# A change to a kernel

A Trainium2 kernel in Tile for eight cores. Each change is traced through the code before it is run; then its result is given, and at the end why.

## The inputs

From the reference program:

~~~python
kernel_name = 'mk_xattn_ffn_d1_seqx_r4_90013c'
~~~

The reference program's inputs, by name, type and shape, before any split over the cores:

~~~text
x: bfloat16 [4, 512, 512]
fside_BxS2xS2_0: bfloat16 [4, 512, 512]
ctx_1024: bfloat16 [4, 512, 256]
L0_ffn_gate_w: bfloat16 [8, 512]
L0_ffn_w1: bfloat16 [8, 512, 2048]
L0_ffn_b1: bfloat16 [8, 2048]
L0_ffn_w2: bfloat16 [8, 2048, 512]
L0_ffn_b2: bfloat16 [8, 512]
~~~

## The kernel

This version passes the check below.

~~~python
import concourse.bass as bass
import concourse.tile as tile
from concourse import mybir
from concourse.libnrt import CoreAddress, get_dma_mask_from_physical
from concourse.libnrt_rust import logical_to_physical_core_id
BF = mybir.dt.bfloat16
F16 = mybir.dt.float16
F32 = mybir.dt.float32
U32 = mybir.dt.uint32
U16 = mybir.dt.uint16
ALU = mybir.AluOpType
ACTF = mybir.ActivationFunctionType
AX = mybir.AxisListType
RND = 1536.0
EPS = 1e-6
LN_EPS = 1e-5
QMAX = 127.0
GROUPS = [list(range(8))]
PRE = 512
def input_shard_spec():
    return {
        "x": (("core_a", "core_b"), "hbm", None),
        "fside_BxS2xS2_0": (("core_a", "core_b"), None, None),
        "ctx_1024": (("core_a", "core_b"), None, None),
    }
def kernel(tc, ins, outs):
    nc = tc.nc
    x, guw, dw_in = ins["x"], ins["fside_BxS2xS2_0"], ins["ctx_1024"]
    gate_w, w1, b1, w2, b2 = (ins["L0_ffn_" + n] for n in ("gate_w", "w1", "b1", "w2", "b2"))
    out = outs[0]
    out_rows = out[:, :, :].rearrange("b s d -> (b s) d")
    V, S, G, PE = nc.vector, nc.scalar, nc.gpsimd, nc.tensor
    with tc.sbuf_pool(name="sb", bufs=1) as sb, tc.psum_pool(name="ps", bufs=7) as pp, \
            tc.psum_pool(name="pq", bufs=1) as pq:
        def T(shape, dt, name):
            return sb.tile(shape, dt, name=name)
        def P(shape, dt, name):
            return pp.tile(shape, dt, name=name, tag="ps")
        ident = T([128, 128], BF, "ident")
        identh = T([128, 128], F16, "identh")
        ones = T([128, 128], BF, "ones")
        xt = T([128, 2, 512], BF, "xt")
        w = T([128, 4, 512], BF, "w")
        dw = T([128, 4, 256], BF, "dw")
        gw = T([8, 512], BF, "gw")
        b1r = T([128, 128], BF, "b1r")
        w1p = T([128, 8, 4, PRE], BF, "w1p")
        gat = [T([128, 8, 512], BF, f"gat{t}") for t in range(2)]
        amall = T([16, 128], BF, "amall")
        lgall = T([1, 8, 8], F32, "lgall")
        epsb = T([128, 1], F32, "epsb")
        dum = T([128, 1], F32, "dum")
        wrm = T([128, 512], BF, "wrm")
        wps = pq.tile([128, 512], F32, name="wps", tag="pq")
        def warm(n, cols=256):
            for _ in range(n):
                PE.matmul(wps[:, 0:cols], ones[:], wrm[:, 0:cols], start=True, stop=True)
        def dummy(func):
            S.activation(dum[:], epsb[:], func)
        axall = T([32, 128], BF, "axall")
        with tc.manual_schedule():
            xr = x[0].rearrange("(t p) d -> p t d", p=128)
            wr = guw[0].rearrange("(t p) d -> p t d", p=128)
            nc.sync.dma_start(out=xt[:, 0, :], in_=xr[:, 0, :])
            nc.scalar.dma_start(out=xt[:, 1, :], in_=xr[:, 1, :])
            nc.sync.dma_start(out=w[:, 0:2, :], in_=wr[:, 0:2, :])
            nc.scalar.dma_start(out=w[:, 2:4, :], in_=wr[:, 2:4, :])
            nc.sync.dma_start(out=dw[:], in_=dw_in[0].rearrange("(t p) d -> p t d", p=128))
            nc.sync.dma_start(out=gw[:], in_=gate_w[:, :])
            nc.sync.dma_start(out=b1r[:], in_=b1[:, :].rearrange("e (t p) -> (e t) p", p=128))
            G.memset(ident[:], 0.0)
            G.affine_select(out=ident[:], in_=ident[:], compare_op=ALU.not_equal, fill=1.0, base=0,
                            pattern=[[-1, 128]], channel_multiplier=1)
            V.memset(epsb[:], LN_EPS)
            V.memset(ones[:], 1.0)
            V.memset(wrm[:], 1.0)
            V.tensor_copy(identh[:], ident[:])
            dummy(ACTF.Sqrt)
            vpid = nc.vector.partition_id()
            partner = (vpid // 2) * 2 + (1 - vpid % 2)
        with tc.collective(replica_groups=GROUPS, sems=6,
                           shared_outs=[axall[:], amall[:], lgall[:], gat[0][:], gat[1][:]]) as cc, tc.manual_schedule():
            G.memset(gat[0][:], 0.0)
            xn = T([128, 2, 512], BF, "xn")
            st = T([128, 2, 6], F32, "st")
            mv = T([128, 2, 2], F32, "mv")
            sd = T([128, 2], F32, "sd")
            rs = T([128, 2], F32, "rs")
            xnT = T([128, 2, 4, 128], BF, "xnT")
            amx = T([128, 2, 4], BF, "amx")
            axo = T([128, 4], BF, "axo")
            wab = T([128, 4, 512], BF, "wab")
            wT = T([128, 4, 512], BF, "wT")
            ptx = []
            def xtrans(t):
                ps = P([128, 4, 128], BF, f"ptx{t}")
                for c in range(4):
                    PE.transpose(ps[:, c, :], xn[:, t, c * 128:(c + 1) * 128], ident[:])
                ptx.append(ps)
            def wtrans(src, dst, c, nm):
                ps = P([128, 512], BF, nm)
                for t in range(4):
                    PE.transpose(ps[:, t * 128:(t + 1) * 128], src[:, t, c * 128:(c + 1) * 128], ident[:])
                S.copy(dst[:, c, :], ps[:])
            def norm(dst, src, mvt, rst, t):
                V.tensor_scalar(dst[:, t, :], src[:, t, :], mvt[:, t, 0:1], rst[:, t:t + 1], ALU.subtract, ALU.mult)
            V.bn_stats(st[:, 0, :], xt[:, 0, :])
            V.bn_aggr(mv[:, 0, :], st[:, 0, :])
            S.activation(sd[:, 0:1], mv[:, 0, 1:2], ACTF.Sqrt, bias=epsb[:])
            V.bn_stats(st[:, 1, :], xt[:, 1, :])
            V.reciprocal(rs[:, 0:1], sd[:, 0:1])
            V.bn_aggr(mv[:, 1, :], st[:, 1, :])
            S.activation(sd[:, 1:2], mv[:, 1, 1:2], ACTF.Sqrt, bias=epsb[:])
            norm(xn, xt, mv, rs, 0)
            V.reciprocal(rs[:, 1:2], sd[:, 1:2])
            norm(xn, xt, mv, rs, 1)
            S.activation(wab[:, 0:2, :], w[:, 0:2, :], ACTF.Abs)
            S.activation(wab[:, 2:4, :], w[:, 2:4, :], ACTF.Abs)
            warm(9, 512)
            xtrans(0)
            xtrans(1)
            def maxrow(dst, src):
                V.tensor_reduce(dst, src, AX.X, ALU.max, apply_absolute_value=True)
            def spread(own, n, allt, sem, nm):
                rp = P([n, 128], BF, nm + "_rp")
                PE.transpose(rp[:], own[:], ident[:])
                row = T([n, 128], BF, nm + "_row")
                V.tensor_copy(row[:], rp[:])
                return cc.remote_dma_broadcast_einops(allt[:], row[:], remote_sem=sem, repeat="R p f -> S (R p) f")
            for t in range(2):
                maxrow(amx[:, t, :], ptx[t][:])
            V.tensor_tensor(axo[:], amx[:, 0, :], amx[:, 1, :], ALU.max)
            incx = spread(axo, 4, axall, cc.sems[5], "ax")
            G.memset(gat[1][:], 0.0)
            dab = T([128, 4, 256], BF, "dab")
            S.activation(dab[:], dw[:], ACTF.Abs)
            for t in range(2):
                S.copy(xnT[:, t, :, :], ptx[t][:])
            V.tensor_tensor(wab[:, 0:2, :], wab[:, 0:2, :], wab[:, 2:4, :], ALU.max)
            V.tensor_tensor(wab[:, 0, :], wab[:, 0, :], wab[:, 1, :], ALU.max)
            V.tensor_tensor(dab[:, 0:2, :], dab[:, 0:2, :], dab[:, 2:4, :], ALU.max)
            for c in range(2):
                wtrans(w, wT, c, f"wt{c}")
            warm(5)
            pw = P([128, 4, 128], BF, "pw")
            for c in range(4):
                PE.transpose(pw[:, c, :], wab[:, 0, c * 128:(c + 1) * 128], ident[:])
            for c in range(2, 4):
                wtrans(w, wT, c, f"wt{c}")
            def recips(a, own, n, name):
                am = T([128, n], F32, name + "_am")
                raw_ = T([128, n], F32, name + "_raw")
                of = T([128, n], F32, name + "_of")
                V.tensor_scalar(am[:], a[:], EPS, None, ALU.max)
                V.tensor_scalar(of[:], a[:], EPS * EPS, EPS, ALU.mult, ALU.max)
                V.reciprocal(raw_[:], am[:])
                V.tensor_tensor(of[:], of[:], own[:], ALU.max)
                return raw_, of
            aw = T([128, 4], F32, "aw")
            V.tensor_reduce(aw[:], pw[:], AX.X, ALU.max)
            V.tensor_tensor(dab[:, 0, :], dab[:, 0, :], dab[:, 1, :], ALU.max)
            raw, axf = recips(aw, axo, 4, "w")
            pd = P([128, 2, 128], BF, "pd")
            for c in range(2):
                PE.transpose(pd[:, c, :], dab[:, 0, c * 128:(c + 1) * 128], ident[:])
            adw = T([128, 2], F32, "adw")
            V.tensor_reduce(adw[:], pd[:], AX.X, ALU.max)
            def smooth(allt, sem, inc, of, raw_, n, name, pre):
                cc.wait_inc(sem, inc, acquire=[allt[:]])
                ap_ = P([128, 8 * n], BF, name + "_ap")
                PE.transpose(ap_[:], allt[:], ident[0:8 * n, 0:8 * n])
                pre()
                q = T([128, n], F32, name + "_q")
                for c in range(n):
                    V.tensor_scalar(q[:, c:c + 1], ap_[:, bass.ds(partner * n + c, 1)], of[:, c:c + 1], raw_[:, c:c + 1],
                                    ALU.max, ALU.mult)
                s_ = T([128, n], F32, name + "_s")
                S.activation(s_[:], q[:], ACTF.Sqrt)
                si = T([128, n], F32, name + "_i")
                V.reciprocal(si[:], s_[:])
                d = T([128, n, 128], BF, name + "_d")
                di = T([128, n, 128], BF, name + "_di")
                for c in range(n):
                    V.tensor_scalar(di[:, c, :], ident[:], si[:, c:c + 1], None, ALU.mult)
                    S.activation(d[:, c, :], ident[:], ACTF.Copy, scale=s_[:, c:c + 1])
                return d, di
            dwT = T([128, 2, 512], BF, "dwT")
            dwps = []
            for c in range(2):
                ps = P([128, 512], BF, f"dwt{c}")
                for t in range(4):
                    PE.transpose(ps[:, t * 128:(t + 1) * 128], dw[:, t, c * 128:(c + 1) * 128], ident[:])
                dwps.append(ps)
            warm(4)
            ds1, ds1i = smooth(axall, cc.sems[5], incx, axf, raw, 4, "s1", lambda: warm(8))
            def preload(lo, hi):
                V.memset(w1p[:, :, 0, lo:lo + 1], 0.0)
                for e in range(8):
                    nc.sync.dma_start(out=w1p[:, e, :, lo:hi], in_=w1[e, :, lo:hi].rearrange("(c p) f -> p c f", p=128))
            preload(0, PRE // 2)
            for c in range(2):
                S.copy(dwT[:, c, :], dwps[c][:])
            wxn = {}
            def scaled(name, lhs, dsx, nch):
                ps = P([128, nch * 128], F32, name)
                for c in range(nch):
                    PE.matmul(ps[:, c * 128:(c + 1) * 128], lhs(c), dsx[:, c, :], start=True, stop=True)
                wxn[name] = ps
            rm = T([128, 6], F32, "rm")
            sc = T([128, 6], BF, "sc")
            scf = T([128, 6], F32, "scf")
            mm = T([128, 6], F32, "mm")
            qn = T([128, 6, 512], F16, "qn")
            xq = T([128, 4, 256], BF, "xq")
            wq = T([128, 4, 512], BF, "wq")
            order = [("x", 0, 0), ("x", 1, 1), ("w", 0, 2), ("w", 2, 3), ("w", 1, 4), ("w", 3, 5)]
            def lhs_of(kind, t):
                if kind == "x":
                    return lambda c: xnT[:, t, c, :]
                return lambda c: wT[:, c, t * 128:(t + 1) * 128]
            for kind, t, i in order:
                scaled(f"ws{i}", lhs_of(kind, t), ds1 if kind == "w" else ds1i, 4)
            def red(i):
                V.tensor_reduce(rm[:, i:i + 1], wxn[f"ws{i}"][:], AX.X, ALU.max, apply_absolute_value=True)
            def mkscale(i, n=2):
                V.tensor_scalar(sc[:, i:i + n], rm[:, i:i + n], EPS, 1.0 / QMAX, ALU.max, ALU.mult)
            def mkm(i, n=2):
                V.reciprocal(mm[:, i:i + n], sc[:, i:i + n])
                G.tensor_copy(scf[:, i:i + n], sc[:, i:i + n])
            def quant(i):
                S.activation(qn[:, i, :], wxn[f"ws{i}"][:], ACTF.Copy, bias=RND, scale=mm[:, i:i + 1])
            tp = {}
            def qtrans(i):
                ps = P([128, 4, 128], F16, f"qt{i}")
                for c in range(4):
                    PE.transpose(ps[:, c, :], qn[:, i, c * 128:(c + 1) * 128], identh[:])
                tp[i] = ps
            def qevac(i, dst, t):
                V.tensor_scalar(dst[:, :, t * 128:(t + 1) * 128], tp[i][:], RND, None, ALU.subtract)
            xd = T([128, 2, 512], BF, "xd")
            tx = {}
            def xdeq(t):
                V.tensor_scalar(xd[:, t, :], qn[:, t, :], RND, scf[:, t:t + 1], ALU.subtract, ALU.mult)
            def xqtrans(t):
                ps = P([128, 4, 128], BF, f"xqt{t}")
                for c in range(4):
                    PE.transpose(ps[:, c, :], xd[:, t, c * 128:(c + 1) * 128], ident[:])
                tx[t] = ps
            def xevac(t):
                V.tensor_copy(xq[:, :, t * 128:(t + 1) * 128], tx[t][:])
            red(0); red(1); mkscale(0)
            red(2); mkm(0)
            quant(0); quant(1)
            warm(8)
            red(3); mkscale(2)
            red(4); mkm(2)
            quant(2); quant(3)
            xdeq(0); mkscale(4, 1)
            xqtrans(0)
            xdeq(1)
            xqtrans(1)
            red(5); mkm(4, 1)
            quant(4)
            mkscale(5, 1)
            qtrans(2)
            xevac(0)
            mkm(5, 1)
            quant(5)
            warm(2)
            qtrans(3)
            xevac(1)
            dummy(ACTF.Silu)
            qevac(2, wq, 0)
            qevac(3, wq, 2)
            hps = {}
            def gateup(j):
                hp = P([128, 2, 256], F32, f"hp{j}")
                for k in range(2):
                    o = j + 2 * k
                    for c in range(4):
                        PE.matmul(hp[:, k, :], wq[:, c, o * 128:(o + 1) * 128], xq[:, c, :], start=(c == 0), stop=(c == 3))
                hps[j] = hp
            qtrans(4)
            gateup(0)
            qtrans(5)
            qevac(4, wq, 1); qevac(5, wq, 3)
            gateup(1)
            warm(6)
            aT = T([128, 2, 256], BF, "aT")
            sil = T([128, 2, 256], BF, "sil")
            amo = T([128, 2], BF, "amo")
            for j in range(2):
                S.activation(sil[:, j, :], hps[j][:, 0, :], ACTF.Silu, scale=scf[:, 2 + 2 * j:3 + 2 * j])
                V.scalar_tensor_tensor(aT[:, j, :], hps[j][:, 1, :], scf[:, 3 + 2 * j:4 + 2 * j], sil[:, j, :],
                                       ALU.mult, ALU.mult)
                maxrow(amo[:, j:j + 1], aT[:, j, :])
            dummy(ACTF.Sqrt)
            inc = spread(amo, 2, amall, cc.sems[0], "am")
            for t in range(2):
                V.tensor_copy(dum[0:1, :], gat[t][0:1, 0, 0:1])
            radw, amf = recips(adw, amo, 2, "dw")
            gp = P([128, 4, 8], BF, "gp")
            for c in range(4):
                PE.transpose(gp[:, c, :], gw[:, c * 128:(c + 1) * 128], ident[0:8, 0:8])
            gT = T([128, 4, 8], BF, "gT")
            gTf = T([128, 4, 8], F32, "gTf")
            S.copy(gT[:], gp[:])
            S.copy(gTf[:], gp[:])
            b1p = P([128, 128], BF, "b1p")
            PE.transpose(b1p[:], b1r[:], ident[:])
            b1T = T([128, 8, 16], F32, "b1T")
            S.copy(b1T[:].rearrange("p e t -> p (e t)"), b1p[:])
            for e in range(8):
                PE.matmul(wps[:, 0:128], w1p[:, e, 0, 0:128], wrm[:, 0:128], start=True, stop=True)
            warm(4)
            ds2, ds2i = smooth(amall, cc.sems[0], inc, amf, radw, 2, "s2", lambda: warm(4))
            preload(PRE // 2, PRE)
            rm2 = T([128, 6], F32, "rm2")
            sc2 = T([128, 6], BF, "sc2")
            scf2 = T([128, 6], F32, "scf2")
            mm2 = T([128, 6], F32, "mm2")
            qn2 = T([128, 6, 256], F16, "qn2")
            aq = T([128, 2, 256], BF, "aq")
            dq = T([128, 2, 512], BF, "dq")
            p2 = {}
            def scaled2(i0, lhs, dsx):
                ps = P([128, 2, 256], F32, f"w2s_{i0}")
                for k in range(2):
                    for c in range(2):
                        PE.matmul(ps[:, k, c * 128:(c + 1) * 128], lhs(k, c), dsx[:, c, :], start=True, stop=True)
                p2[i0] = ps
            def red2(i0):
                V.tensor_reduce(rm2[:, i0:i0 + 2], p2[i0][:], AX.X, ALU.max, apply_absolute_value=True)
            def mkscale2(i0, n):
                V.tensor_scalar(sc2[:, i0:i0 + n], rm2[:, i0:i0 + n], EPS, 1.0 / QMAX, ALU.max, ALU.mult)
            def mkm2(i0, n):
                V.reciprocal(mm2[:, i0:i0 + n], sc2[:, i0:i0 + n])
                G.tensor_copy(scf2[:, i0:i0 + n], sc2[:, i0:i0 + n])
            def quant2(i0):
                for k in range(2):
                    S.activation(qn2[:, i0 + k, :], p2[i0][:, k, :], ACTF.Copy, bias=RND, scale=mm2[:, i0 + k:i0 + k + 1])
            t2 = {}
            def qtrans2(i0):
                ps = P([128, 2, 2, 128], F16, f"q2t_{i0}")
                for k in range(2):
                    for c in range(2):
                        PE.transpose(ps[:, c, k, :], qn2[:, i0 + k, c * 128:(c + 1) * 128], identh[:])
                t2[i0] = ps
            def qevac2(i0, dst, lo):
                V.tensor_scalar(dst[:, :, lo:lo + 256], t2[i0][:].rearrange("p c k o -> p c (k o)"), RND, None, ALU.subtract)
            scaled2(2, lambda k, c: dwT[:, c, k * 128:(k + 1) * 128], ds2)
            scaled2(4, lambda k, c: dwT[:, c, (k + 2) * 128:(k + 3) * 128], ds2)
            scaled2(0, lambda k, c: aT[:, c, k * 128:(k + 1) * 128], ds2i)
            dqn = T([128, 4, 256], BF, "dqn")
            def ddeq(k):
                V.tensor_scalar(dqn[:, k, :], qn2[:, 2 + k, :], RND, scf2[:, 2 + k:3 + k], ALU.subtract, ALU.mult)
            def dtrans(k0):
                ps = P([128, 2, 2, 128], BF, f"dqt_{k0}")
                for k in range(2):
                    for c in range(2):
                        PE.transpose(ps[:, c, k, :], dqn[:, k0 + k, c * 128:(c + 1) * 128], ident[:])
                S.copy(dq[:, :, k0 * 128:k0 * 128 + 256], ps[:].rearrange("p c k o -> p c (k o)"))
            red2(2); red2(4); mkscale2(2, 4)
            mkm2(2, 4)
            quant2(2)
            quant2(4)
            red2(0); mkscale2(0, 2)
            ddeq(0); ddeq(1)
            mkm2(0, 2)
            warm(10)
            dtrans(0)
            for k in range(2):
                V.tensor_scalar(qn2[:, k, :], p2[0][:, k, :], mm2[:, k:k + 1], RND, ALU.mult, ALU.add)
            ddeq(2); ddeq(3)
            warm(2)
            qtrans2(0)
            dtrans(2)
            qevac2(0, aq, 0)
            x1 = T([128, 2, 512], F32, "x1")
            st2 = T([128, 2, 6], F32, "st2")
            mv2 = T([128, 2, 2], F32, "mv2")
            sd2 = T([128, 2], F32, "sd2")
            rs2 = T([128, 2], F32, "rs2")
            nb2 = T([128, 1], F32, "nb2")
            xn2 = T([128, 2, 512], BF, "xn2")
            yps = []
            for t in range(2):
                yp = P([128, 512], F32, f"yp{t}")
                for j in range(2):
                    PE.matmul(yp[:], aq[:, j, t * 128:(t + 1) * 128], dq[:, j, :], start=(j == 0), stop=(j == 1))
                yps.append(yp)
            warm(30)
            for t in range(2):
                V.scalar_tensor_tensor(x1[:, t, :], yps[t][:], scf2[:, t:t + 1], xt[:, t, :], ALU.mult, ALU.add)
            V.bn_stats(st2[:, 0, :], x1[:, 0, :])
            V.bn_aggr(mv2[:, 0, :], st2[:, 0, :])
            S.activation(sd2[:, 0:1], mv2[:, 0, 1:2], ACTF.Sqrt, bias=epsb[:])
            V.bn_stats(st2[:, 1, :], x1[:, 1, :])
            V.reciprocal(rs2[:, 0:1], sd2[:, 0:1])
            V.bn_aggr(mv2[:, 1, :], st2[:, 1, :])
            S.activation(sd2[:, 1:2], mv2[:, 1, 1:2], ACTF.Sqrt, bias=epsb[:])
            norm(xn2, x1, mv2, rs2, 0)
            V.reciprocal(rs2[:, 1:2], sd2[:, 1:2])
            norm(xn2, x1, mv2, rs2, 1)
            dummy(ACTF.Gelu_apprx_tanh)
            xsp = P([128, 4], F32, "xsp")
            for c in range(4):
                for t in range(2):
                    PE.matmul(xsp[:, c:c + 1], xn2[:, t, c * 128:(c + 1) * 128], ones[:, 0:1], start=(t == 0), stop=(t == 1))
            xs = T([128, 4], F32, "xs")
            V.tensor_copy(xs[:], xsp[:])
            lp = P([1, 8], F32, "lp")
            for c in range(4):
                PE.matmul(lp[:], xs[:, c:c + 1], gTf[:, c, :], start=(c == 0), stop=(c == 3))
            lr = T([1, 8], F32, "lr")
            V.tensor_copy(lr[:], lp[:])
            inc = cc.remote_dma_broadcast_einops(lgall[:], lr[:], remote_sem=cc.sems[1], repeat="R p f -> S p R f")
            xn2T = T([128, 4, 256], BF, "xn2T")
            for c0 in range(0, 4, 2):
                ps = P([128, 2, 256], BF, f"x2t{c0}")
                for k in range(2):
                    for t in range(2):
                        PE.transpose(ps[:, k, t * 128:(t + 1) * 128], xn2[:, t, (c0 + k) * 128:(c0 + k + 1) * 128], ident[:])
                (V.tensor_copy if c0 else S.copy)(xn2T[:, c0:c0 + 2, :], ps[:])
            Lp = P([128, 2, 8], F32, "Lp")
            for t in range(2):
                for c in range(4):
                    PE.matmul(Lp[:, t, :], xn2T[:, c, t * 128:(t + 1) * 128], gT[:, c, :], start=(c == 0), stop=(c == 3))
            L = T([128, 2, 8], F32, "L")
            V.tensor_copy(L[:], Lp[:])
            cc.wait_inc(cc.sems[1], inc, acquire=[lgall[:]])
            lsum = T([1, 8], F32, "lsum")
            V.tensor_reduce(lsum[:], lgall[:].rearrange("p r e -> p e r"), AX.X, ALU.add)
            top = T([1, 8], F32, "top")
            V.max(top[:], lsum[:])
            idx = T([1, 8], U32, "idx")
            V.max_index(idx[:], top[:], lsum[:])
            NR = 2048 - PRE
            w1s = [T([128, 4, NR], BF, f"w1s{k}") for k in range(2)]
            w2s = [T([128, 16, 512], BF, f"w2s{k}") for k in range(2)]
            b2s = T([128, 2, 512], BF, "b2s")
            warm(8)
            b1s = T([128, 2, 16], F32, "b1s")
            ls = T([128, 2, 2], F32, "ls")
            es = []
            ep = []
            ev = []
            def load(eng, k):
                return eng.value_load(idx[0:1, k:k + 1], min_val=0, max_val=7)
            for k in range(2):
                es.append(load(nc.sync, k))
                src = w1[bass.ds(es[k], 1), :, :].rearrange("e (c p) f -> p (e c) f", p=128)
                for lo in range(0, NR, 512):
                    nc.sync.dma_start(out=w1s[k][:, :, lo:lo + 512], in_=src[:, :, PRE + lo:PRE + lo + 512])
                ev.append(load(nc.vector, k))
                V.tensor_copy(b1s[:, k, :], b1T[:, bass.ds(ev[k], 1), :].rearrange("p e t -> p (e t)"))
            for k in range(2):
                nc.sync.dma_start(out=b2s[:, k, :], in_=b2[bass.ds(es[k], 1), :].to_broadcast([128, 512]))
                src = w2[bass.ds(es[k], 1), :, :].rearrange("e (t p) d -> p (e t) d", p=128)
                for q in range(4):
                    nc.sync.dma_start(out=w2s[k][:, q * 4:(q + 1) * 4, :], in_=src[:, q * 4:(q + 1) * 4, :])
                V.tensor_copy(ls[:, :, k:k + 1], L[:, :, bass.ds(ev[k], 1)])
            hT = [T([128, 16, 256], BF, f"hT{k}") for k in range(2)]
            def hid(k, f):
                ps = P([128, 256], F32, f"fh{k}_{f}")
                for c in range(4):
                    if f < PRE // 128:
                        lhs = w1p[:, bass.ds(ep[k], 1), c, f * 128:(f + 1) * 128].rearrange("p e f -> p (e f)")
                    else:
                        lhs = w1s[k][:, c, f * 128 - PRE:f * 128 - PRE + 128]
                    PE.matmul(ps[:], lhs, xn2T[:, c, :], start=(c == 0), stop=(c == 3))
                S.activation(hT[k][:, f, :], ps[:], ACTF.Gelu_apprx_tanh, bias=b1s[:, k, f:f + 1])
            for k in range(2):
                ep.append(load(nc.tensor, k))
                for f in range(PRE // 128):
                    hid(k, f)
            for k in range(2):
                for f in range(PRE // 128, 16):
                    hid(k, f)
            mx = T([128, 2], F32, "mx")
            V.tensor_tensor(mx[:], ls[:, :, 0], ls[:, :, 1], ALU.max)
            df = T([128, 2, 2], F32, "df")
            for k in range(2):
                V.tensor_tensor(df[:, :, k], ls[:, :, k], mx[:], ALU.subtract)
            ex = T([128, 2, 2], F32, "ex")
            S.activation(ex[:], df[:], ACTF.Exp)
            sm = T([128, 2], F32, "sm")
            V.tensor_tensor(sm[:], ex[:, :, 0], ex[:, :, 1], ALU.add)
            V.reciprocal(sm[:], sm[:])
            rw = T([128, 2, 2], F32, "rw")
            for k in range(2):
                V.tensor_tensor(rw[:, :, k], ex[:, :, k], sm[:], ALU.mult)
            for t in range(2):
                for k in range(2):
                    V.scalar_tensor_tensor(x1[:, t, :], b2s[:, k, :], rw[:, t, k:k + 1], x1[:, t, :], ALU.mult, ALU.add)
            fin = [T([128, 512], BF, f"fin{t}") for t in range(2)]
            acc = [T([128, 512], F32, f"acc{t}") for t in range(2)]
            ov = out_rows.rearrange("(r t p) d -> t p r d", t=2, p=128)
            def send(i, t, lo, hi):
                for arm in tc.SwitchCoreId([mybir.EngineType.Pool], n=128):
                    r = arm.logical % 8
                    base = arm.logical - r
                    p0 = logical_to_physical_core_id(base, arm.node_id_4)
                    if r == 0:
                        total = 0
                        for q in range(1, 8):
                            pq_ = logical_to_physical_core_id(base + q, arm.node_id_4)
                            total += get_dma_mask_from_physical(pq_, p0).bit_count()
                        cc.wait_inc(cc.sems[2 + i], total, acquire=[gat[t][:, :, lo:hi]])
                    else:
                        dst = CoreAddress.from_physical(p0)
                        cc.remote_dma(gat[t][:, r, lo:hi], fin[t][:, lo:hi], remote_sem=cc.sems[2 + i], pid=dst.pnc,
                                      routing_id=dst.rid, dma_engine_mask=get_dma_mask_from_physical(arm.pa.phys, p0))
            def store(t, lo, hi):
                nc.sync.dma_start(out=ov[t][:, 0:1, lo:hi], in_=fin[t][:, lo:hi].rearrange("p (o d) -> p o d", o=1))
                nc.sync.dma_start(out=ov[t][:, 1:8, lo:hi], in_=gat[t][:, 1:8, lo:hi])
            pieces = [(0, 0, 512), (1, 0, 256), (1, 256, 512)]
            for i, (t, lo, hi) in enumerate(pieces):
                for k in range(2):
                    ps = P([128, hi - lo], F32, f"fy{i}{k}")
                    for f in range(16):
                        PE.matmul(ps[:], hT[k][:, f, t * 128:(t + 1) * 128], w2s[k][:, f, lo:hi], start=(f == 0), stop=(f == 15))
                    if k == 0:
                        V.scalar_tensor_tensor(acc[t][:, lo:hi], ps[:], rw[:, t, 0:1], x1[:, t, lo:hi], ALU.mult, ALU.add)
                    else:
                        V.scalar_tensor_tensor(fin[t][:, lo:hi], ps[:], rw[:, t, 1:2], acc[t][:, lo:hi], ALU.mult, ALU.add)
                send(i, t, lo, hi)
                store(t, lo, hi)
~~~

## The check

Each version is built for the chip and then run in the instruction-level simulator with its race detector on. The run must end, and the outputs must be finite and agree with the reference within bounds. A version can fail by a data race, a semaphore race, a deadlock, NaN or inf, wrong values, a read of memory that it has not written, or a refusal by the build. The simulator fills memory that was never written with NaN and refuses most reads of bytes that still belong to an earlier tile. Tile gives a tile its slot at its first write; tiles of one tag take their slots in the order in which the code first writes them, while other ready work may be reordered; a deadlock over slots is found when the kernel is built.

## Change 1, to the kernel above

~~~diff
--- before.py
+++ after.py
@@ -78,7 +78,7 @@
             dummy(ACTF.Sqrt)
             vpid = nc.vector.partition_id()
             partner = (vpid // 2) * 2 + (1 - vpid % 2)
-        with tc.collective(replica_groups=GROUPS, sems=6,
+        with tc.collective(replica_groups=GROUPS, sems=7,
                            shared_outs=[axall[:], amall[:], lgall[:], gat[0][:], gat[1][:]]) as cc, tc.manual_schedule():
             G.memset(gat[0][:], 0.0)
             xn = T([128, 2, 512], BF, "xn")
@@ -110,38 +110,37 @@
             V.bn_stats(st[:, 1, :], xt[:, 1, :])
             V.reciprocal(rs[:, 0:1], sd[:, 0:1])
             V.bn_aggr(mv[:, 1, :], st[:, 1, :])
+            S.activation(wab[:, 0, :], w[:, 0, :], ACTF.Abs)
             S.activation(sd[:, 1:2], mv[:, 1, 1:2], ACTF.Sqrt, bias=epsb[:])
             norm(xn, xt, mv, rs, 0)
             V.reciprocal(rs[:, 1:2], sd[:, 1:2])
             norm(xn, xt, mv, rs, 1)
-            S.activation(wab[:, 0:2, :], w[:, 0:2, :], ACTF.Abs)
-            S.activation(wab[:, 2:4, :], w[:, 2:4, :], ACTF.Abs)
-            warm(9, 512)
+            for t in range(1, 4):
+                S.activation(wab[:, t, :], w[:, t, :], ACTF.Abs)
             xtrans(0)
             xtrans(1)
             def maxrow(dst, src):
                 V.tensor_reduce(dst, src, AX.X, ALU.max, apply_absolute_value=True)
-            def spread(own, n, allt, sem, nm):
+            def spread(own, n, allt, sem, nm, between=lambda: None):
                 rp = P([n, 128], BF, nm + "_rp")
                 PE.transpose(rp[:], own[:], ident[:])
                 row = T([n, 128], BF, nm + "_row")
+                between()
                 V.tensor_copy(row[:], rp[:])
                 return cc.remote_dma_broadcast_einops(allt[:], row[:], remote_sem=sem, repeat="R p f -> S (R p) f")
             for t in range(2):
                 maxrow(amx[:, t, :], ptx[t][:])
+            V.tensor_tensor(wab[:, 0:2, :], wab[:, 0:2, :], wab[:, 2:4, :], ALU.max)
             V.tensor_tensor(axo[:], amx[:, 0, :], amx[:, 1, :], ALU.max)
-            incx = spread(axo, 4, axall, cc.sems[5], "ax")
-            G.memset(gat[1][:], 0.0)
+            incx = spread(axo, 4, axall, cc.sems[6], "ax", lambda: V.tensor_tensor(
+                wab[:, 0, :], wab[:, 0, :], wab[:, 1, :], ALU.max))
             dab = T([128, 4, 256], BF, "dab")
             S.activation(dab[:], dw[:], ACTF.Abs)
             for t in range(2):
                 S.copy(xnT[:, t, :, :], ptx[t][:])
-            V.tensor_tensor(wab[:, 0:2, :], wab[:, 0:2, :], wab[:, 2:4, :], ALU.max)
-            V.tensor_tensor(wab[:, 0, :], wab[:, 0, :], wab[:, 1, :], ALU.max)
             V.tensor_tensor(dab[:, 0:2, :], dab[:, 0:2, :], dab[:, 2:4, :], ALU.max)
             for c in range(2):
                 wtrans(w, wT, c, f"wt{c}")
-            warm(5)
             pw = P([128, 4, 128], BF, "pw")
             for c in range(4):
                 PE.transpose(pw[:, c, :], wab[:, 0, c * 128:(c + 1) * 128], ident[:])
@@ -158,8 +157,8 @@
                 return raw_, of
             aw = T([128, 4], F32, "aw")
             V.tensor_reduce(aw[:], pw[:], AX.X, ALU.max)
+            raw, axf = recips(aw, axo, 4, "w")
             V.tensor_tensor(dab[:, 0, :], dab[:, 0, :], dab[:, 1, :], ALU.max)
-            raw, axf = recips(aw, axo, 4, "w")
             pd = P([128, 2, 128], BF, "pd")
             for c in range(2):
                 PE.transpose(pd[:, c, :], dab[:, 0, c * 128:(c + 1) * 128], ident[:])
@@ -171,9 +170,8 @@
                 PE.transpose(ap_[:], allt[:], ident[0:8 * n, 0:8 * n])
                 pre()
                 q = T([128, n], F32, name + "_q")
-                for c in range(n):
-                    V.tensor_scalar(q[:, c:c + 1], ap_[:, bass.ds(partner * n + c, 1)], of[:, c:c + 1], raw_[:, c:c + 1],
-                                    ALU.max, ALU.mult)
+                V.tensor_tensor(q[:], ap_[:, bass.ds(partner * n, n)], of[:], ALU.max)
+                V.tensor_tensor(q[:], q[:], raw_[:], ALU.mult)
                 s_ = T([128, n], F32, name + "_s")
                 S.activation(s_[:], q[:], ACTF.Sqrt)
                 si = T([128, n], F32, name + "_i")
@@ -181,25 +179,21 @@
                 d = T([128, n, 128], BF, name + "_d")
                 di = T([128, n, 128], BF, name + "_di")
                 for c in range(n):
-                    V.tensor_scalar(di[:, c, :], ident[:], si[:, c:c + 1], None, ALU.mult)
-                    S.activation(d[:, c, :], ident[:], ACTF.Copy, scale=s_[:, c:c + 1])
+                    V.tensor_scalar((di if n == 4 else d)[:, c, :], ident[:], (si if n == 4 else s_)[:, c:c + 1], None, ALU.mult)
+                for c in range(n):
+                    if n == 4:
+                        S.activation(d[:, c, :], ident[:], ACTF.Copy, scale=s_[:, c:c + 1])
+                    else:
+                        V.tensor_scalar(di[:, c, :], ident[:], si[:, c:c + 1], None, ALU.mult)
                 return d, di
             dwT = T([128, 2, 512], BF, "dwT")
-            dwps = []
-            for c in range(2):
-                ps = P([128, 512], BF, f"dwt{c}")
-                for t in range(4):
-                    PE.transpose(ps[:, t * 128:(t + 1) * 128], dw[:, t, c * 128:(c + 1) * 128], ident[:])
-                dwps.append(ps)
             warm(4)
-            ds1, ds1i = smooth(axall, cc.sems[5], incx, axf, raw, 4, "s1", lambda: warm(8))
+            ds1, ds1i = smooth(axall, cc.sems[6], incx, axf, raw, 4, "s1", lambda: warm(8))
             def preload(lo, hi):
                 V.memset(w1p[:, :, 0, lo:lo + 1], 0.0)
                 for e in range(8):
                     nc.sync.dma_start(out=w1p[:, e, :, lo:hi], in_=w1[e, :, lo:hi].rearrange("(c p) f -> p c f", p=128))
             preload(0, PRE // 2)
-            for c in range(2):
-                S.copy(dwT[:, c, :], dwps[c][:])
             wxn = {}
             def scaled(name, lhs, dsx, nch):
                 ps = P([128, nch * 128], F32, name)
@@ -248,11 +242,17 @@
                 tx[t] = ps
             def xevac(t):
                 V.tensor_copy(xq[:, :, t * 128:(t + 1) * 128], tx[t][:])
+            junk = T([128, 512], BF, "junk")
+            wsa = T([128, 2, 512], BF, "wsa")
+            def redabs(i):
+                S.activation(wsa[:, i - 2, :], wxn[f"ws{i}"][:], ACTF.Abs)
+                V.tensor_scalar(junk[:], wsa[:, i - 2, :], 0.0, None, ALU.max, ALU.max, accum_out=rm[:, i:i + 1])
             red(0); red(1); mkscale(0)
-            red(2); mkm(0)
+            redabs(2); mkm(0)
+            redabs(3)
             quant(0); quant(1)
             warm(8)
-            red(3); mkscale(2)
+            mkscale(2)
             red(4); mkm(2)
             quant(2); quant(3)
             xdeq(0); mkscale(4, 1)
@@ -266,6 +266,7 @@
             xevac(0)
             mkm(5, 1)
             quant(5)
+            G.memset(gat[1][:], 0.0)
             warm(2)
             qtrans(3)
             xevac(1)
@@ -281,11 +282,10 @@
                         PE.matmul(hp[:, k, :], wq[:, c, o * 128:(o + 1) * 128], xq[:, c, :], start=(c == 0), stop=(c == 3))
                 hps[j] = hp
             qtrans(4)
+            qtrans(5)
             gateup(0)
-            qtrans(5)
             qevac(4, wq, 1); qevac(5, wq, 3)
             gateup(1)
-            warm(6)
             aT = T([128, 2, 256], BF, "aT")
             sil = T([128, 2, 256], BF, "sil")
             amo = T([128, 2], BF, "amo")
@@ -299,6 +299,12 @@
             for t in range(2):
                 V.tensor_copy(dum[0:1, :], gat[t][0:1, 0, 0:1])
             radw, amf = recips(adw, amo, 2, "dw")
+            dwps = []
+            for c in range(2):
+                ps = P([128, 512], BF, f"dwt{c}")
+                for t in range(4):
+                    PE.transpose(ps[:, t * 128:(t + 1) * 128], dw[:, t, c * 128:(c + 1) * 128], ident[:])
+                dwps.append(ps)
             gp = P([128, 4, 8], BF, "gp")
             for c in range(4):
                 PE.transpose(gp[:, c, :], gw[:, c * 128:(c + 1) * 128], ident[0:8, 0:8])
@@ -310,6 +316,8 @@
             PE.transpose(b1p[:], b1r[:], ident[:])
             b1T = T([128, 8, 16], F32, "b1T")
             S.copy(b1T[:].rearrange("p e t -> p (e t)"), b1p[:])
+            for c in range(2):
+                S.copy(dwT[:, c, :], dwps[c][:])
             for e in range(8):
                 PE.matmul(wps[:, 0:128], w1p[:, e, 0, 0:128], wrm[:, 0:128], start=True, stop=True)
             warm(4)
@@ -359,14 +367,22 @@
                 for k in range(2):
                     for c in range(2):
                         PE.transpose(ps[:, c, k, :], dqn[:, k0 + k, c * 128:(c + 1) * 128], ident[:])
-                S.copy(dq[:, :, k0 * 128:k0 * 128 + 256], ps[:].rearrange("p c k o -> p c (k o)"))
-            red2(2); red2(4); mkscale2(2, 4)
-            mkm2(2, 4)
+                (V.tensor_copy if k0 else S.copy)(dq[:, :, k0 * 128:k0 * 128 + 256], ps[:].rearrange("p c k o -> p c (k o)"))
+            ws2a = T([128, 2, 512], BF, "ws2a")
+            def redabs2(i0, b):
+                S.activation(ws2a[:, b, :], p2[i0][:].rearrange("p k n -> p (k n)"), ACTF.Abs)
+                for k in range(2):
+                    V.tensor_scalar(junk[:, 0:256], ws2a[:, b, k * 256:k * 256 + 256], 0.0, None, ALU.max, ALU.max,
+                                    accum_out=rm2[:, i0 + k:i0 + k + 1])
+            red2(2); mkscale2(2, 2)
+            redabs2(4, 0); mkm2(2, 2); mkscale2(4, 2)
+            redabs2(0, 1)
             quant2(2)
             quant2(4)
-            red2(0); mkscale2(0, 2)
-            ddeq(0); ddeq(1)
+            mkm2(4, 2); mkscale2(0, 2)
+            ddeq(0)
             mkm2(0, 2)
+            ddeq(1)
             warm(10)
             dtrans(0)
             for k in range(2):
@@ -374,8 +390,8 @@
             ddeq(2); ddeq(3)
             warm(2)
             qtrans2(0)
+            S.activation(aq[:], t2[0][:].rearrange("p c k o -> p c (k o)"), ACTF.Copy, bias=-RND)
             dtrans(2)
-            qevac2(0, aq, 0)
             x1 = T([128, 2, 512], F32, "x1")
             st2 = T([128, 2, 6], F32, "st2")
             mv2 = T([128, 2, 2], F32, "mv2")
@@ -390,18 +406,25 @@
                     PE.matmul(yp[:], aq[:, j, t * 128:(t + 1) * 128], dq[:, j, :], start=(j == 0), stop=(j == 1))
                 yps.append(yp)
             warm(30)
-            for t in range(2):
-                V.scalar_tensor_tensor(x1[:, t, :], yps[t][:], scf2[:, t:t + 1], xt[:, t, :], ALU.mult, ALU.add)
-            V.bn_stats(st2[:, 0, :], x1[:, 0, :])
-            V.bn_aggr(mv2[:, 0, :], st2[:, 0, :])
-            S.activation(sd2[:, 0:1], mv2[:, 0, 1:2], ACTF.Sqrt, bias=epsb[:])
-            V.bn_stats(st2[:, 1, :], x1[:, 1, :])
-            V.reciprocal(rs2[:, 0:1], sd2[:, 0:1])
-            V.bn_aggr(mv2[:, 1, :], st2[:, 1, :])
-            S.activation(sd2[:, 1:2], mv2[:, 1, 1:2], ACTF.Sqrt, bias=epsb[:])
-            norm(xn2, x1, mv2, rs2, 0)
-            V.reciprocal(rs2[:, 1:2], sd2[:, 1:2])
-            norm(xn2, x1, mv2, rs2, 1)
+            sm1 = T([128, 2], F32, "sm1")
+            sq1 = T([128, 2], F32, "sq1")
+            mu = T([128, 2], F32, "mu")
+            var = T([128, 2], F32, "var")
+            sqj = T([128, 512], BF, "sqj")
+            for t in range(2):
+                V.scalar_tensor_tensor(x1[:, t, :], yps[t][:], scf2[:, t:t + 1], xt[:, t, :], ALU.mult, ALU.add,
+                                       accum_out=sm1[:, t:t + 1])
+                S.activation(sqj[:], x1[:, t, :], ACTF.Square, accum_out=sq1[:, t:t + 1])
+            for t in range(2):
+                c = slice(t, t + 1)
+                V.tensor_scalar(mu[:, c], sm1[:, c], 1.0 / 512, None, ALU.mult)
+            V.tensor_tensor(var[:], mu[:], sm1[:], ALU.mult)
+            for t in range(2):
+                c = slice(t, t + 1)
+                V.tensor_tensor(var[:, c], sq1[:, c], var[:, c], ALU.subtract)
+                S.activation(sd2[:, c], var[:, c], ACTF.Sqrt, bias=epsb[:], scale=1.0 / 512)
+                V.reciprocal(rs2[:, c], sd2[:, c])
+                V.tensor_scalar(xn2[:, t, :], x1[:, t, :], mu[:, c], rs2[:, c], ALU.subtract, ALU.mult)
             dummy(ACTF.Gelu_apprx_tanh)
             xsp = P([128, 4], F32, "xsp")
             for c in range(4):
@@ -514,7 +537,7 @@
             def store(t, lo, hi):
                 nc.sync.dma_start(out=ov[t][:, 0:1, lo:hi], in_=fin[t][:, lo:hi].rearrange("p (o d) -> p o d", o=1))
                 nc.sync.dma_start(out=ov[t][:, 1:8, lo:hi], in_=gat[t][:, 1:8, lo:hi])
-            pieces = [(0, 0, 512), (1, 0, 256), (1, 256, 512)]
+            pieces = [(0, 0, 512), (1, 0, 256), (1, 256, 384), (1, 384, 512)]
             for i, (t, lo, hi) in enumerate(pieces):
                 for k in range(2):
                     ps = P([128, hi - lo], F32, f"fy{i}{k}")
~~~

### Trace

1. The hunks, in order.
 - `sems=7`, and `spread`/`smooth` for the x maxima move to `cc.sems[6]`.
 - Abs of `w` is split per row tile, with `wab[:, 0, :]` issued early; `warm(9, 512)` and `warm(5)` go; the `wab` folds move, one through `between`.
 - `G.memset(gat[1][:], 0.0)` moves to after `quant(5)`.
 - `recips` and the last `dab` fold swap.
 - `smooth` uses two `tensor_tensor` in place of n `tensor_scalar`; `d`/`di` change engine for n = 2.
 - The `dwt` transposes (tag `ps`) and the `dwT` copies move later.
 - New `junk`, `wsa`, `redabs` replace `red(2)`, `red(3)`; `qtrans(5)` goes before `gateup(0)`; `warm(6)` goes.
 - `dtrans(2)` evacuates on VectorE; new `ws2a`, `redabs2`; the order of `mkscale2`, `mkm2`, `quant2` in the second quantisation changes.
 - `aq` is evacuated by ScalarE; the layer norm uses sums `sm1`, `sq1`; `pieces` grows to four.

2. Semaphores. Is an index shared now? `send` uses `cc.sems[2 + i]` for i = 0..3, so 2, 3, 4, 5. The x spread has 6, amax has 0, logits have 1. Seven in all, each with one user. It closes on `sems=7`.

3. `gat[1]` memset. Could a remote write arrive before it? Peers send only after their wait on sems[1], which needs this core's logits broadcast. That broadcast reads `lr`, written by VectorE after `V.tensor_copy(dum[0:1, :], gat[t][0:1, 0, 0:1])`, which reads the memset's result. VectorE is strict FIFO by the Trainium skill's PSUM page, and `dum` waits for the memset, so the chain still holds with the memset in its later place.

4. `wab`. The first fold reads rows 0..3; row 0 is written by the early Abs, rows 1, 2, 3 by `for t in range(1, 4)`. All writers precede the fold in code. The second fold, in `between`, precedes the `pw` transposes. `wps` loses its early writes, but nothing reads it. Closed.

5. `smooth`. `ap_[:, bass.ds(partner * n, n)]` with partner at most 7 ends at 7n + n = 8n, the tile width. One PSUM operand, `of` in SBUF; legal on VectorE. For n = 2 both loops fill `d` and `di` for c = 0, 1. For n = 4 likewise. Closed.

6. PSUM slots, seven of tag `ps`. Writes run `s1_ap, ws0..ws5, xqt0, xqt1, qt2, qt3, qt4, qt5, hp0, hp1, am_rp, dwt0, dwt1, gp, b1p, s2_ap`. `xqt1` needs ws0 gone: `quant(0)` is earlier in code. `qt5` needs ws4 or an older slot: `quant(4)` is earlier. `hp0` needs one slot free: `xevac(0)` and `quant(5)` are earlier. At `b1p` the live set is at most hp0, hp1, am_rp, dwt0, dwt1, gp, b1p = 7, and `s2_ap` follows hp0, whose readers are earlier. No cycle.

7. First quantisation with `redabs`. `wsa[:, i - 2, :]` has indices 0, 1 for i = 2, 3. Does `mkscale(2)` have `rm[:, 2:4]`? Both `redabs` calls precede it. ScalarE runs Abs 2, Abs 3, `quant(0)`, `quant(1)`; `mm[:, 0:2]` comes from `mkm(0)`, coded before `quant(0)`. `mkm(2)` precedes `quant(2)`, `quant(3)`. The maximum is now taken over bf16 values, a shift of a fraction of a percent. Closed.

8. Second quantisation, writer by writer. `mm2` is `[128, 6]`, and its only writer is `V.reciprocal(mm2[:, i0:i0 + n], sc2[:, i0:i0 + n])` in `mkm2`. The new order in code:
 - `red2(2); mkscale2(2, 2)` writes `rm2` and `sc2` columns 2, 3.
 - `redabs2(4, 0); mkm2(2, 2); mkscale2(4, 2)` writes `rm2` 4, 5, then `mm2` 2, 3, then `sc2` 4, 5.
 - `redabs2(0, 1)` writes `rm2` 0, 1.
 - `quant2(2)` reads `mm2[:, 2:3]`, `mm2[:, 3:4]`: written.
 - `quant2(4)` reads `mm2[:, i0 + k:i0 + k + 1]`, that is columns 4 and 5.
 - `mkm2(4, 2)` writes `mm2` columns 4 and 5, in the line after.

9. Does anything else fill `mm2[:, 4:6]` before `quant2(4)`? The old `mkm2(2, 4)` wrote columns 2..5 at once and stood before both quants; the new `mkm2(2, 2)` stops at column 3. `mm2` is a single tile in the bufs=1 pool under its own name, with no memset. Dependencies follow code order, so the later `mkm2(4, 2)` is only a write after the read and makes nothing wait for it; reordering cannot bring it forward past that read. `quant2(4)` therefore scales with bytes never written, on every schedule and every core. From there NaN would pass into `qn2[:, 4:6, :]`, `dqn`, `dq` and `yp`.

10. Remaining places. `scf2[:, 4:6]` is written by `mkm2(4, 2)` before `ddeq(2)`, so that one is sound; `mkm2(0, 2)` precedes the VectorE quant of columns 0, 1. `aq` takes `[128, 2, 256]` from `t2[0]`, whole. The norm: `var = (sq1 - mu*sm1)/512` through `scale=1.0 / 512`, correct. `pieces` 384..512 stays inside `fin` and `gat`.

11. Weighing. The certain fault is the read of `mm2[:, 4:6]` ahead of its only writer. It is met first in the run as a read of unwritten bytes; the NaN that fills them would be the visible sign, so a NaN finding is the nearest alternative. The forecast is a failure at `quant2(4)` for reading memory not yet written.

Verdict before the run: it reads memory that it has not written, or goes out of bounds (chance of passing: 3 in 100).

### Result

The version read memory that it had not written, or went out of bounds.

~~~text
concourse.bass_interp.WorkerFailure: Worker process crashed during simulation: 1 (exit code 1), 2 (exit code 1), 3 (exit code 1), 4 (exit code 1), 5 (exit code 1), 6 (exit code 1), 7 (exit code 1), 8 (exit code 1)
Worker 1 raised RuntimeError: Attempt to read data for sbuf tensor mm2_510 (id: 74) accessed memory that's uninitialized
(The other workers' errors are in this exception's `raised`, and on stderr.)
~~~

## Trying a fix

Steps 8 and 9 found this fault. The `mm2_510` that Worker 1 names is the tile `mm2`, whose columns 4 and 5 `quant2(4)` reads. The repair must put `mkm2(4, 2)` before that call; its input `sc2[:, 4:6]` is already written by `mkscale2(4, 2)`.

~~~diff
--- before.py
+++ after.py
@@ -379,6 +379,6 @@
             redabs2(0, 1)
             quant2(2)
+            mkm2(4, 2); mkscale2(0, 2)
             quant2(4)
-            mkm2(4, 2); mkscale2(0, 2)
             ddeq(0)
             mkm2(0, 2)
~~~

Every column of `mm2` then has its writer ahead of its reader. VectorE reaches `mkm2(4, 2)` after the maxima of `redabs2(0, 1)`, whose Abs on ScalarE stands before both quants, so no circular wait arises. The swap adds no tile or PSUM slot. What remains is what the stop hid: maxima taken over bf16 values, the new variance feeding the expert choice, and the fourth piece on `cc.sems[5]`. Each looks sound, so a pass is likely. Chance of passing: 87 in 100.

The patched version passed the check.

The pass confirms that the unwritten read is gone and that the rest of the change meets the check; no hunk is proven alone, and the patched version was not run on a chip. The patch cures the fault by moving the producer ahead of its reader. It also moves `mkscale2(0, 2)`, which this fault did not need: that call writes `sc2[:, 0:2]` and leaves `mm2` alone. Placing `mkm2(4, 2)` right after `mkscale2(4, 2)` would also supply it.

## Why change 1 failed

A read depends only on writes coded before it; this rule comes from the code and Tile's tracking. The earlier kernel was protected by `mkm2(2, 4)`, which stood before both quants.

A chip would be harmed too (not run): with no producer to wait for, ScalarE would scale by whatever bytes SBUF held, and the quantisation of half of the down weights would rest on them.

The trace in hindsight. Steps 8 and 9 decided it, by listing the columns that each `mkm2` call writes.

The live set in step 6 is right: "at most hp0, hp1, am_rp, dwt0, dwt1, gp, b1p = 7, and `s2_ap` follows hp0, whose readers are earlier". The list of writes that the step opens with is only a part of the order: it leaves out `ptx0`, `ptx1`, `ax_rp`, `wt0` to `wt3`, `pw` and `pd`, all of tag `ps` and first written before `s1_ap`, and every tile of that tag after `s2_ap`, so its "No cycle" was not shown for those.

Step 1 says that `d`/`di` change engine for n = 2; only `d` does, and `di` stays on VectorE. The conclusion of step 3 holds, but the wait on sems[1] by itself holds no send: later reads of `lgall` wait for the count, and the peers' sends follow because `fin` comes from `lgall` through `idx`.

The result settles that the unwritten read is met as a refusal and not as NaN. The pass of the patched version, which shares the other changes, leaves no check failure in semaphores, slots or `gat[1]`.

To carry over. When a batched producer such as `mkm2(2, 4)` is split into calls over fewer columns, list the columns each call writes and check that every consumer, here `quant2(4)`, stands after the call that fills its own columns.
